# A change to a kernel

A Trainium2 kernel in Tile. Each change is traced through the code before it is run; then its result is given, and at the end why.

## The inputs

From the reference program:

~~~python
kernel_name = 'mk_seq_postln_d1_jaxref_r8_14a54f'
~~~

The reference program's inputs, by name, type and shape:

~~~text
L0_attn_hidden_states: float32 [2, 512, 512]
L0_attn_Wq: float32 [512, 4096]
L0_attn_Wk: float32 [512, 1024]
L0_attn_Wv: float32 [512, 1024]
L0_attn_Wo: float32 [4096, 512]
L0_ffn_W_base: float32 [512, 512]
L0_ffn_b_base: float32 [512]
L0_ffn_W_router: float32 [8, 512]
L0_ffn_b_router: float32 [8]
L0_ffn_lora_A: float32 [8, 512, 16]
L0_ffn_lora_B: float32 [8, 16, 512]
~~~

## The kernel

This version passes the check below. Parts that the changes do not touch are left out, as marked.

~~~python
from contextlib import ExitStack, nullcontext
import concourse.bass as bass
import concourse.tile as tile
from concourse import mybir
from concourse.masks import make_identity
from concourse._compat import with_exitstack
F32 = mybir.dt.float32
F32R = mybir.dt.float32r
F16 = mybir.dt.float16
I32 = mybir.dt.int32
BF16 = mybir.dt.bfloat16
AF = mybir.ActivationFunctionType
# ... lines 13 to 18 stand in the diff
NG = 8
# ... lines 20 to 32 stand in the diff
    tc: tile.TileContext,
    x: bass.AP,
    xt: bass.AP,
    wq: bass.AP,
    wk: bass.AP,
    wv: bass.AP,
    wo: bass.AP,
    w_base: bass.AP,
    lar_in: bass.AP,
    bias_in: bass.AP,
    lora_b: bass.AP,
    out: bass.AP,
):
    nc = tc.nc
    const = ctx.enter_context(tc.tile_pool(name="const", bufs=1))
    sb = ctx.enter_context(tc.tile_pool(name="sb", bufs=1))
    ps = ctx.enter_context(tc.tile_pool(name="ps", bufs=1, space=bass.MemoryType.PSUM))
    x_rows = x.rearrange("b (t p) d -> (b t) p d", p=P)
    out_rows = out.rearrange("b (t p) d -> (b t) p d", p=P)
# ... lines 52 to 80 stand in the diff
        return raw
    def split(hi, lo, view):
        nc.gpsimd.tensor_scalar(hi, view, 1.0, 1.0, ALU.mult, ALU.mult)
        nc.gpsimd.tensor_tensor(lo, view, f(hi), ALU.subtract)
    def split16(hi, lo, view, by, fast=False):
        if fast:
            first = nc.scalar.activation(hi, view, AF.Copy, scale=by)
        nc.gpsimd.tensor_scalar(view, view, by, 1.0, ALU.mult, ALU.mult)
        if not fast:
            first = nc.gpsimd.tensor_scalar(hi, view, 1.0, 1.0, ALU.mult, ALU.mult)
        return first.ins, nc.gpsimd.tensor_tensor(lo, view, hi, ALU.subtract).ins
    def amax(dst, view):
        nc.vector.tensor_reduce(dst, view, AX.X, ALU.max, apply_absolute_value=True)
    def total(sq, n, name, tag="pj"):
        tot = ps.tile([P, 8], F32, tag=tag, name=f"tot{name}", bufs=4 if tag == "S" else 2)
        nc.tensor.matmul(tot[:, :n], ones, sq[:, :n], start=True, stop=True)
        return tot
    def scales(sc, tot, n):
        nc.vector.tensor_scalar(
            tot[:, :n].bitcast(I32), tot[:, :n].bitcast(I32), 24, 23,
            ALU.logical_shift_right, ALU.logical_shift_left,
        )
        nc.vector.tensor_scalar(sc[:, 0, :n], tot[:, :n], 2.0**-109, 2.0 ** (64 - TOP), ALU.max, ALU.mult)
        nc.vector.reciprocal(sc[:, 1, :n], sc[:, 0, :n])
    W, SC, LAST = {}, {}, {}
    def source(g, j):
        if j < 4:
            return wq[g * HPG + j]
        if j < 6:
            return (wk, wv)[j - 4][g]
        r0 = (g * HPG + j - 6) * P
        return wo[r0 : r0 + P, :]
    def w_tile(g, j):
        shape = [P, 2, KC, P] if j < 6 else [P, 2, HID]
        tag, bufs = ("w", 12) if j < 6 else ("wo", 8)
        W[(g, j)] = sb.tile(shape, F16, tag=tag, name=f"w{g}_{j}", bufs=bufs)
        return [W[(g, j)][:, q].rearrange("p a c -> p (a c)") if j < 6 else W[(g, j)][:, q] for q in range(2)]
    def prepare(g, js, raws=None):
        if raws is None:
            raws = [load_raw(source(g, j), f"{g}_{j}", j >= 6) for j in js]
            yield
        name = f"{g}_{js[0]}"
        rows = js[0] >= 6
        n = 1 if rows else 6
        if (g, rows) not in SC:
            yield from measure(g, js, raws, name, rows, n)
        sc = SC[(g, rows)]
        for k, (j, raw) in enumerate(zip(js, raws)):
            j = 0 if rows else j
            LAST[(g, js[k])] = split16(*w_tile(g, js[k]), raw, sc[:, 1, j : j + 1], g == 0)
            if k % 2:
                yield
    def measure(g, js, raws, name, rows, n):
        mx = sb.tile([P, 8], F32, tag="mx", name=f"mx{name}", bufs=2)
        for k, (j, raw) in enumerate(zip(js, raws)):
            j = k + 1 if rows else j
            with behind(mybir.EngineType.DVE) if g > 1 and not rows else nullcontext():
                amax(mx[:, j : j + 1], raw)
            if k % 2:
                yield
        sc = sb.tile([P, 2, 8], F32, tag="sc", name=f"sc{name}", bufs=8)
        if rows:
            amax(mx[:, 0:1], mx[:, 1:5])
        sq = sb.tile([P, 8], F32, tag="sq", name=f"sq{name}", bufs=2)
        nc.scalar.activation(sq[:, :n], mx[:, :n], AF.Square)
        scales(sc, total(sq, n, name), n)
        SC[(g, rows)] = sc
        yield
    xT, XS, CK = {}, {}, {}
    def halves(tags, name, shape):
        return [sb.tile(shape, F32R, tag=t, name=f"{name}{q}", bufs=n) for q, (t, n) in enumerate(tags)]
    def x_factors(b, sc, col):
        xs = sb.tile([P, 4], F32, tag=f"xs{b}", name=f"xs{b}")
        t = sc[:, 0, col : col + 1]
        nc.vector.tensor_scalar(xs[:, 0:1], t, t, -SCALE / CUT**2, ALU.mult, ALU.mult)
        nc.vector.tensor_scalar(xs[:, 1:2], t, 1 / CUT, None, ALU.mult)
        XS[b] = (xs[:, 0:1], xs[:, 1:2], sc[:, 1, col : col + 1])
        ck = sb.tile([P, 8], F32, tag=f"ck{b}", name=f"ck{b}")
        nc.vector.tensor_scalar(
            ck[:, :6], SC[(0, False)][:, 1, :6], sc[:, 1, col : col + 1], CUT, ALU.mult, ALU.mult
# ... lines 161 to 166 left out
    def split_x(b, raws):
        xT[b] = sb.tile([P, 2, KC, S], F16, tag=f"xT{b}", name=f"xT{b}")
# ... lines 169 to 172 left out
    def load_x(b):
        for t in range(b * NT, b * NT + NT):
            acc[t] = sb.tile([P, HID], F32, tag="acc", name=f"acc{t}", bufs=8)
            sync_load(acc[t], x_rows[t])
    def mm3(dst, pairs, first=True, last=True):
        n = len(pairs)
        for j, (a, b) in enumerate(pairs):
            nc.tensor.matmul(dst, a, b, start=first and j == 0, stop=last and j == n - 1)
    def cut_psum(hi, lo, psrc, by):
        nc.scalar.activation(hi, psrc, AF.Copy, scale=by)
        return nc.vector.scalar_tensor_tensor(lo, psrc, by, hi, ALU.mult, ALU.subtract).ins
    KT, QT, VT, LM = {}, {}, {}, {}
    WR, XR = {}, {}
    def project(dst, g, b, j, chunks=range(KC)):
        pairs = []
        for c in chunks:
            if g:
                w2, x2 = W[(g, j)], xT[b]
                wh, wl, xh, xl = w2[:, 0, c, :], w2[:, 1, c, :], x2[:, 0, c, :], x2[:, 1, c, :]
            else:
                wh, wl, xh, xl = (a[:, c, :] for a in (*WR[j], *XR[b]))
            pairs += [(wh, xh), (wh, xl), (wl, xh)]
        mm3(dst, pairs, chunks[0] == 0, chunks[-1] == KC - 1)
    def cut(b, g, j):
        return CUT if g else CK[b][:, j : j + 1]
    def factors(g, b):
        lm = sb.tile([P, 8], F32, tag="lm", name=f"lm{g}_{b}", bufs=3)
        sc = SC[(g, False)]
# ... lines 201 to 211 stand in the diff
    def mul_k(g, b, tag="pj"):
        pk = pj(f"pk{g}_{b}", tag)
        project(pk, g, b, 4)
        return pk
    def end_k(g, b, pk):
        k2 = sb.tile([P, 2, S], F16, tag="K", name=f"k{g}_{b}", bufs=2)
        cut_psum(k2[:, 0, :], k2[:, 1, :], pk, cut(b, g, 4))
        KT[(g, b)] = k2
    def mul_q(g, b, h, tag="pj"):
        pq = pj(f"pq{g}_{b}_{h}", tag)
# ... lines 222 to 305 stand in the diff
    def out_factor(g, b):
        lm = LM[(g, b)]
        nc.vector.tensor_scalar(
            lm[:, 7:8], SC[(g, False)][:, 0, 5:6], XS[b][1], SC[(g, True)][:, 0, 0:1], ALU.mult, ALU.mult
        )
    def unit_c(g, b, i, first):
        o2 = OT.pop((g, b, i))
        if first:
            out_factor(g, b)
        pw = ps.tile([P, HID], F32, tag="wo", name=f"pw{g}_{b}_{i}", bufs=1)
# ... lines 316 to 322 stand in the diff
        nc.vector.scalar_tensor_tensor(a, pw, LM[(g, b)][:, 7:8], a, ALU.mult, ALU.add)
# ... lines 324 to 398 stand in the diff
        nc.vector.scalar_tensor_tensor(sup, tmp, 1.0, zc, ALU.add, ALU.is_gt, accum_out=s[:, 0:1])
        nc.vector.scalar_tensor_tensor(tmp, kk, s[:, 0:1], zc, ALU.is_equal, ALU.mult, accum_out=s[:, 1:2])
        nc.vector.reciprocal(s[:, 3:4], s[:, 0:1])
        nc.vector.tensor_scalar(s[:, 2:3], s[:, 1:2], -1.0, s[:, 3:4], ALU.add, ALU.mult)
        nc.vector.tensor_scalar(w, z, s[:, 2:3], 0.0, ALU.subtract, ALU.max)
        hw = sb.tile([P, NE, NR], F32, tag="hw", name=f"hw{t}")
        nc.vector.tensor_tensor(
            hw, pb[:, : NE * NR].rearrange("p (e r) -> p e r", e=NE),
            w.unsqueeze(2).broadcast_to([P, NE, NR]), ALU.mult,
        )
        H[t] = hw
    def lora_mid(t, last):
# ... lines 411 to 426 stand in the diff
        a = acc[t]
        st = statistics(a, f"a{t}")
# ... lines 429 to 446 stand in the diff
        yield
    def done(gen):
# ... lines 449 to 456 stand in the diff
    groups += [(g, b) for b in range(NB) for g in (NG - 2, NG - 1)]
    starts = {g: groups.index((g, 0)) for g in range(NG)}
    units = [(g, b, i if (g, b) != groups[-1] else NT - 1 - i) for g, b in groups for i in range(NT)]
    JS = (4, 0, 1, 5, 2, 3)
    ROWS = (6, 7, 8, 9)
    mx = sb.tile([P, 24], F32, tag="mx0", name="mx0")
    x_raw = [[sb.tile([P, S], F32, tag="acc", name=f"xraw{b}_{c}", bufs=8) for c in range(KC)] for b in range(NB)]
    XR[0] = halves((("base0", 1), ("base1", 1)), "xr0", [P, KC, S])
    XR[1] = halves((("xr0", 1), ("xr1", 1)), "xr1", [P, KC, S])
    w_raw, PK = {}, {}
    ET = mybir.EngineType
    def load_w(j):
        w_raw[j] = load_raw(source(0, j), f"0_{j}")
        WR[j] = halves((("w", 12), ("w", 12)), f"wr{j}_", [P, KC, P])
    def w_hi(j, copy):
        copy(WR[j][0].rearrange("p a c -> p (a c)"), w_raw[j])
    def w_lo(j, engine):
        hi, lo = (a.rearrange("p a c -> p (a c)") for a in WR[j])
        engine.tensor_tensor(lo, w_raw[j], f(hi), ALU.subtract)
    def x_hi(b, c):
        nc.scalar.copy(XR[b][0][:, c, :], x_raw[b][c])
    def x_lo(b, c, engine):
        engine.tensor_tensor(XR[b][1][:, c, :], x_raw[b][c], f(XR[b][0][:, c, :]), ALU.subtract)
    def x_max(b, c):
        amax(mx[:, 9 + 4 * b + c : 10 + 4 * b + c], x_raw[b][c])
    def w_max(j):
        amax(mx[:, j : j + 1], w_raw[j])
    def park(j, tag):
        PK[j] = pj(f"park{j}", tag)
        project(PK[j], 0, 0, j)
    def w_squares(dst, raw, tag):
# ... lines 488 to 515 stand in the diff
        park(0, "pj")
        w_hi(1, nc.scalar.copy)
        w_lo(1, nc.gpsimd)
        park(1, "PV")
        w_hi(5, nc.scalar.copy)
        w_hi(2, nc.scalar.copy)
        w_lo(2, nc.gpsimd)
        w_hi(3, nc.scalar.copy)
        w_lo(3, nc.gpsimd)
        for c in range(KC):
            x_max(0, c)
        w_max(4)
        w_max(5)
        amax(mx[:, 6:7], mx[:, 9:13])
        for j in range(4):
            w_squares(sq0[:, j : j + 1], w_raw[j], "S")
        nc.scalar.activation(sq0[:, 4:7], mx[:, 4:7], AF.Square)
        w_lo(5, nc.vector)
        tot = total(sq0, 7, "0", "S")
        park(5, "wo")
        for c in (0, 1):
            x_hi(1, c)
            x_lo(1, c, nc.gpsimd)
        sc = sb.tile([P, 2, 8], F32, tag="sc0", name="sc0")
        SC[(0, False)] = sc
        scales(sc, tot, 7)
        x_factors(0, sc, 6)
        end_k(0, 0, PK[4])
# ... lines 544 to 579 stand in the diff
            plan[u].append(gen)
    def behind_all(gen, *ins):
        while True:
            with ExitStack() as stack:
                for i in ins:
                    stack.enter_context(tc.issue_after(i))
                if next(gen, "end") == "end":
                    return
            yield
    def late_x(b, after):
        yield from behind_all(convert_x(b), *LAST[after])
    at(prepare(0, ROWS, wo_raw), 0, 0, 0)
# ... lines 592 to 622 stand in the diff
        first = b * NT
# ... lines 624 to 635 stand in the diff
        for token in TAIL.split():
            kind, t = token[0], int(token[1:])
            if kind in pieces:
                next(pieces[kind][t], None)
# ... lines 640 to 646 stand in the diff
                store(t, PA[t], stats["f", t])
    LB, LC = 1, 2
    for s in range(len(units) - NT):
        if s < len(units):
# ... lines 651 to 669 stand in the diff
            done(unit_c(*u, n % NT == 0))
# ... lines 671 to 681 stand in the diff
def _layout(inputs):
    import numpy as np
    a = {k.split("_", 2)[2]: np.asarray(v) for k, v in inputs.items()}
    def blocks(w):
        return w.reshape(KC, P, -1, P).transpose(2, 1, 0, 3)
    def rows(w):
        return w.reshape(KC, P, -1).transpose(1, 0, 2)
    x = a["hidden_states"]
    lar = np.concatenate([a["lora_A"].transpose(1, 0, 2).reshape(HID, NE * NR), a["W_router"].T], axis=1)
    out = {
        "x": x,
        "xt": x.transpose(0, 2, 1).reshape(NB, KC, P, S).transpose(0, 2, 1, 3),
        "wq": blocks(a["Wq"]),
        "wk": blocks(a["Wk"]),
        "wv": blocks(a["Wv"]),
        "wo": a["Wo"],
        "base": rows(a["W_base"].T),
        "lar": rows(lar),
        "bias": np.concatenate([a["b_base"], a["b_router"]])[None, :],
        "lora_b": a["lora_B"].reshape(NE * NR, HID),
    }
    return {k: np.ascontiguousarray(v) for k, v in out.items()}
def kernel(**inputs):
# ... lines 705 to 711 left out
    for name, a in _layout(inputs).items():
        arrays[f"in_{name}_dram"] = a
        args.append(nc.dram_tensor(f"in_{name}_dram", a.shape, _mybir.dt.from_np(a.dtype), kind="ExternalInput").ap())
    for i, (shape, dtype) in enumerate(_OUTS):
        dt = _mybir.dt.from_np(_np.dtype(dtype))
        args.append(nc.dram_tensor(f"out_{i}_dram", shape, dt, kind="ExternalOutput").ap())
# ... lines 718 to 722 left out
~~~

## The check

Each version is built for the chip and then run in the instruction-level simulator with its race detector on. The run must end, and the outputs must be finite and agree with the reference within bounds. A version can fail by a data race, a semaphore race, a deadlock, NaN or inf, wrong values, a read of memory that it has not written, or a refusal by the build. The simulator fills memory that was never written with NaN and refuses most reads of bytes that still belong to an earlier tile. Tile gives a tile its slot at its first write; tiles of one tag take their slots in the order in which the code first writes them, while other ready work may be reordered; a deadlock over slots is found when the kernel is built. The race detector takes semaphore waits and drains, with what follows from them, as order. Queue order serves between TensorE's matmuls and transposes, except in the row-tile case below; on another engine it does not order a compute instruction's write after an earlier compute instruction's read, whatever the distance. It also counts as data races, when nothing orders them, two engines on one PSUM bank and 32-partition quadrant, reads included; two matmuls from different row tiles of one tiling mode into one bank and quadrant; and two Pool instructions in which different Q7 cores both read or both write the same 16 partitions, the cores being counted from each operand's start partition. A wait on an engine's compute instruction covers its earlier compute instructions. Most reads of SBUF or PSUM bytes last written under another tensor's name are refused, padding included.

## Change 1, to the kernel above

~~~diff
--- before.py
+++ after.py
@@ -13,6 +13,7 @@
 ALU = mybir.AluOpType
 AX = mybir.AxisListType
 P = 128
+R = P // 4
 NB, S, HID = 2, 512, 512
 NT = S // P
 KC = HID // P
@@ -20,13 +21,14 @@
 HPG = 4
 NE, NR = 8, 16
 NL = NE * NR + NE
-NQ = 6
 SCALE = float(P) ** -0.5
 NEG = -1.0e30
 BIG = 3.0e38
 EPS = 1e-5
 TOP = 15
 CUT = 2.0**-18
+XTOP = 11
+HTOP = 16
 @with_exitstack
 def kernel_body(
     ctx: ExitStack,
@@ -52,29 +54,31 @@
     warm = const.tile([P, S], BF16, tag="warm", name="warm")
     nc.vector.memset(warm, 0.0)
     wps = ps.tile([P, S], F32, tag="PV", name="wps", bufs=1)
-    for j in range(10):
+    for j in range(9):
         nc.tensor.matmul(wps, warm[:, :P], warm, start=True, stop=True)
     ident = const.tile([P, P], F32, tag="ident", name="ident")
     make_identity(nc, ident)
     mask = const.tile([P, S], F32, tag="mask", name="mask")
     nc.gpsimd.memset(mask, 0.0)
-    nc.gpsimd.affine_select(
-        out=mask[:, S - P : S], in_=mask[:, S - P : S], pattern=[[-1, P]],
-        compare_op=ALU.is_ge, fill=NEG, base=0, channel_multiplier=1,
-    )
+    for h in range(HPG):
+        tri = mask[h * R : (h + 1) * R, S - R : S]
+        nc.gpsimd.affine_select(
+            out=tri, in_=tri, pattern=[[-1, R]], compare_op=ALU.is_ge, fill=NEG, base=0, channel_multiplier=1,
+        )
     cmh = const.tile([P, 1], F32, tag="cmh", name="cmh")
     nc.gpsimd.memset(cmh, -0.5)
+    ident16 = const.tile([P, P], F16, tag="ident16", name="ident16")
+    nc.gpsimd.tensor_scalar(ident16, ident, 1.0, 1.0, ALU.mult, ALU.mult)
+    vts = [const.tile([P, 5, NT, P], F16, tag=f"vt{k}", name=f"vt{k}") for k in range(2)]
+    for vt in vts:
+        nc.gpsimd.memset(vt[:, 3:], 0.0)
     ones = const.tile([P, P], F32, tag="ones", name="ones")
     nc.gpsimd.memset(ones, 1.0)
     acc = {}
     def f(ap):
         return ap.bitcast(F32)
-    hist = []
     def sync_load(dst, src):
-        with tc.issue_after(hist[-3]) if len(hist) > 2 else nullcontext():
-            return nc.sync.dma_start(dst, src)
-    def sync_transpose(dst, src):
-        hist.append(nc.sync.dma_start_transpose(dst, src).ins)
+        return nc.sync.dma_start(dst, src)
     def load_raw(src, name, rows=False):
         raw = sb.tile([P, 512], F32, tag="rawo" if rows else "raw", name=f"raw_{name}", bufs=4 if rows else 6)
         sync_load(raw, src if len(src.shape) == 2 else src.rearrange("p a c -> p (a c)"))
@@ -201,11 +205,9 @@
         first = (g, b) == (0, 0)
         engine = nc.vector if first else nc.gpsimd
         engine.tensor_scalar(lm[:, 4:5], sc[:, 0, 4:5], XS[b][0], 1.0, ALU.mult, ALU.mult)
-        step = 1 if first else HPG
-        for h in range(0, HPG, step):
-            engine.tensor_scalar(
-                lm[:, h : h + step], sc[:, 0, h : h + step], lm[:, 4:5], -(2.0**-80), ALU.mult, ALU.min
-            )
+        for h in range(HPG):
+            on = slice(h * R, (h + 1) * R)
+            engine.tensor_scalar(lm[on, 0:1], sc[on, 0, h : h + 1], lm[on, 4:5], -(2.0**-80), ALU.mult, ALU.min)
         LM[(g, b)] = lm
     def pj(name, tag="pj"):
         return ps.tile([P, S], F32, tag=tag, name=name, bufs={"pj": 2, "S": 4}.get(tag, 1))
@@ -222,84 +224,162 @@
         project(pq, g, b, h)
         return pq
     def end_q(g, b, h, pq):
-        q2 = sb.tile([P, 2, S], F16, tag="Q", name=f"q{g}_{b}_{h}", bufs=NQ)
-        QT[(g, b, h)] = q2
-        return cut_psum(q2[:, 0, :], q2[:, 1, :], pq, cut(b, g, h))
+        if h == 0:
+            QT[(g, b)] = sb.tile([P, 2, HPG * NT, HPG, R], F16, tag="Q", name=f"q{g}_{b}", bufs=2)
+        q2 = QT[(g, b)][:, :, :, h, :]
+        return cut_psum(q2[:, 0], q2[:, 1], pq.rearrange("p (j q) -> p j q", q=R), cut(b, g, h))
     def mul_v(g, b, tag="pj"):
         pv = pj(f"pvp{g}_{b}", tag)
-        project(pv, g, b, 5)
+        if not g:
+            project(pv, g, b, 5)
+            return pv
+        w2, x2 = W[(g, 5)], xT[b]
+        for t in range(NT):
+            on = slice(t * P, t * P + P)
+            pairs = []
+            for c in range(KC):
+                pairs += [(x2[:, q, c, on], w2[:, r, c, :]) for q, r in ((0, 0), (0, 1), (1, 0))]
+            mm3(pv[:, on], pairs)
         return pv
     def end_v(g, b, pv):
-        v2 = sb.tile([P, 2, S], F16, tag="V2", name=f"v2{g}_{b}")
-        cut_psum(v2[:, 0, :], v2[:, 1, :], pv, cut(b, g, 5))
-        vt = sb.tile([P, 2 * NT, P], F16, tag="VT", name=f"vt{g}_{b}", bufs=2)
-        sync_transpose(vt, v2.rearrange("p a s -> p (a s)"))
+        vt = vts[b].rearrange("p a t d -> p a (t d)")
+        dst = vt
+        if not g:
+            dst = sb.tile([P, 2, S], F16, tag="v2", name=f"v2{b}", bufs=1)
+        cut_psum(dst[:, 0, :], dst[:, 1, :], pv, cut(b, g, 5))
+        VT[(g, b)] = dst
+    def turn_v(g, b):
+        vt = vts[b]
+        if not g:
+            src = VT[(g, b)].rearrange("p a s -> p (a s)")
+            turn_blocks(vt[:, :2].rearrange("p a t d -> p (a t) d"), src)
         VT[(g, b)] = vt
+        high, low, twice, once, four = (vt[:, k] for k in range(5))
+        def copy(dst, src):
+            nc.gpsimd.tensor_scalar(dst, src, 1.0, 1.0, ALU.mult, ALU.mult)
+        r = 2 * R
+        for k in range(2):
+            copy(twice[k * r : k * r + r], high[:r])
+        copy(once[:r], low[:r])
+        copy(four[:R], high[:R])
+        copy(four[R:r], low[:R])
+        copy(four[P - R :], high[:R])
+    def turn_blocks(dst, src, tag="pj"):
+        n = dst.shape[1]
+        px = ps.tile([P, 8, P], F16, tag=tag, name="px", bufs=4 if tag == "S" else 2)
+        for k in range(n):
+            nc.tensor.transpose(px[:, k, :], src[:, k * P : (k + 1) * P], ident16)
+        nc.scalar.copy(dst, px[:, :n, :])
     def proj(g, b, j):
         if j == 4:
             factors(g, b)
             end_k(g, b, mul_k(g, b))
         elif j == 5:
             end_v(g, b, mul_v(g, b))
+            turn_v(g, b)
         else:
             end_q(g, b, j, mul_q(g, b, j))
-    PT = {}
+    PT, PH = {}, {}
     def unit_a(g, b, i, whole=True):
-        n = P * (i + 1)
-        k2, lm = KT[(g, b)], LM[(g, b)]
-        phl = sb.tile([P, 2, 2, 2, n], F16, tag="PHL", name=f"phl{g}_{b}_{i}", bufs=2)
-        pt = sb.tile([P, 2, 2, 2, i + 1, P], F16, tag="PT", name=f"pt{g}_{b}_{i}", bufs=2)
+        k2, lm, q2 = KT[(g, b)], LM[(g, b)], QT[(g, b)]
+        m = 2 * i + 1
+        nb = 4 * m + 2
+        phl = sb.tile([P, nb * P], F16, tag="PHL", name=f"phl{g}_{b}_{i}", bufs=2)
         es = []
-        st = sb.tile([P, 4, HPG], F32, tag="ast", name=f"ast{g}_{b}_{i}", bufs=3)
+        st = sb.tile([P, 4, 4], F32, tag="ast", name=f"ast{g}_{b}_{i}", bufs=3)
+        full = i * P
         def cut_p(h):
             nc.vector.reciprocal(st[:, 2, h : h + 2], st[:, 1, h : h + 2])
             nc.vector.scalar_tensor_tensor(
                 st[:, 3, h : h + 2], st[:, 2, h : h + 2], 32768.0, es[h + 1][:, :2], ALU.mult, ALU.max
             )
-            pair = h // 2
-            for j in range(2):
-                cut_psum(phl[:, pair, 0, j, :], phl[:, pair, 1, j, :], es[h + j][:, :n], st[:, 3, h + j : h + j + 1])
-            sync_transpose(
-                pt[:, pair].rearrange("p a h t q -> p (a h t) q"), phl[:, pair].rearrange("p a h n -> p (a h n)")
-            )
-        for h in range(HPG):
-            q2 = QT[(g, b, h)]
-            sc = ps.tile([P, S], F32, tag="S", name=f"s{g}_{b}_{i}_{h}", bufs=4)
-            qs = slice(i * P, (i + 1) * P)
-            mm3(sc[:, :n], [
-                (q2[:, 0, qs], k2[:, 0, :n]),
-                (q2[:, 0, qs], k2[:, 1, :n]),
-                (q2[:, 1, qs], k2[:, 0, :n]),
-            ])
+            for j in (h, h + 1):
+                src, by = es[j], st[:, 3, j : j + 1]
+                n = full + (j + 1) * R
+                p = phl[:, (j * m + (j == 3)) * P :]
+                lows = p[:, full + P :]
+                def high(dst, src):
+                    nc.scalar.activation(dst, src, AF.Copy, scale=by)
+                def low(dst, at, k):
+                    nc.vector.scalar_tensor_tensor(dst, src[:, at : at + k], by, p[:, at : at + k], ALU.mult, ALU.subtract)
+                if j > 1:
+                    if j == 2:
+                        nc.scalar.copy(
+                            p[:, : (m + 1) * P].rearrange("p (k a) -> p k a", k=2)[:, :, n:],
+                            mask[:, : 2 * R].rearrange("p (k a) -> p k a", k=2),
+                        )
+                    high(p[:, :n], src[:, :n])
+                    low(lows[:, :n], 0, n)
+                    continue
+                if j:
+                    high(p[:, :n], src[:, :n])
+                else:
+                    if i:
+                        high(p[:, :full], src[:, :full])
+                    high(
+                        p[:, full : full + 3 * R].rearrange("p (a k) -> p a k", a=3),
+                        src[:, full:n].unsqueeze(1).broadcast_to([P, 3, R]),
+                    )
+                if i:
+                    low(lows[:, :full], 0, full)
+                low(p[:, full + (3 - j) * R : full + P][:, : n - full], full, n - full)
+        for j in range(4):
+            n = full + (j + 1) * R
+            qh, ql = (q2[:, a, HPG * i + j].rearrange("p h q -> p (h q)") for a in range(2))
+            sc = ps.tile([P, S], F32, tag="S", name=f"s{g}_{b}_{i}_{j}", bufs=4)
+            mm3(sc[:, :n], [(qh, k2[:, 0, :n]), (qh, k2[:, 1, :n]), (ql, k2[:, 0, :n])])
             nc.vector.tensor_tensor_reduce(
-                out=sc[:, :n], in0=sc[:, :n], in1=mask[:, S - n :], scale=lm[:, h : h + 1], scalar=BIG,
-                op0=ALU.add, op1=ALU.min, accum_out=st[:, 0, h : h + 1],
+                out=sc[:, :n], in0=sc[:, :n], in1=mask[:, S - n :], scale=lm[:, 0:1], scalar=BIG,
+                op0=ALU.add, op1=ALU.min, accum_out=st[:, 0, j : j + 1],
             )
             nc.scalar.activation(
-                sc[:, :n], sc[:, :n], AF.Exp, bias=st[:, 0, h : h + 1], scale=-1.0, accum_out=st[:, 1, h : h + 1]
+                sc[:, :n], sc[:, :n], AF.Exp, bias=st[:, 0, j : j + 1], scale=-1.0, accum_out=st[:, 1, j : j + 1]
             )
             es.append(sc)
-            if whole and h % 2:
-                cut_p(h - 1)
-        PT[(g, b, i)] = pt
+            if whole and j % 2:
+                cut_p(j - 1)
+        PH[(g, b, i)] = phl
         yield
         if not whole:
             for h in (0, 2):
                 cut_p(h)
                 yield
+    def unit_t(g, b, i, tag="pj"):
+        phl = PH.pop((g, b, i))
+        nb = 8 * i + 6
+        PT[(g, b, i)] = pt = sb.tile([P, nb, P], F16, tag="PT", name=f"pt{g}_{b}_{i}", bufs=2)
+        for k in range(0, nb, 8):
+            n = min(nb, k + 8)
+            turn_blocks(pt[:, k:n, :], phl[:, k * P : n * P], tag)
+            yield
     OT = {}
     def unit_b(g, b, i):
         vt = VT[(g, b)]
         pt = PT.pop((g, b, i))
-        pv = ps.tile([P, HPG, P], F32, tag="PV", name=f"pv{g}_{b}_{i}")
+        pv = ps.tile([P, HPG, 4, R], F32, tag="PV", name=f"pv{g}_{b}_{i}")
+        dst = pv.rearrange("p h j q -> p j h q")
+        m = 2 * i + 1
+        def blocks(start, step):
+            return pt[:, start : start + step + 1 : step].rearrange("p j (h q) -> p j h q", q=R)
+        def three(kt, start, step):
+            vh, vl = vt[:, 0, kt, :], vt[:, 1, kt, :]
+            ph, pl = (blocks(at, step) for at in (start + kt, start + kt + i + 1))
+            return [(vh, ph), (vh, pl), (vl, ph)]
+        pairs = []
+        for kt in range(i):
+            pairs += three(kt, 0, m)
+        if i:
+            mm3(dst[:, :2], pairs, last=False)
+        twice, once, four = (vt[:, k, i, :] for k in (2, 3, 4))
+        p0, p1 = (pt[:, k, :].rearrange("p (h q) -> p h q", q=R) for k in (i, m + i))
+        mm3(dst[:, 0], [(four, p0)], i == 0, i == 0)
+        mm3(dst[:, 1], [(twice, p1), (once, p1)], i == 0)
         pairs = []
         for kt in range(i + 1):
-            vh, vl = vt[:, kt, :], vt[:, NT + kt, :]
-            ph, pl = pt[:, :, 0, :, kt, :], pt[:, :, 1, :, kt, :]
-            pairs += [(vh, ph), (vh, pl), (vl, ph)]
-        mm3(pv, pairs)
-        yield
-        o2 = sb.tile([P, 2, HPG, P], F16, tag="O", name=f"o{g}_{b}_{i}", bufs=2)
+            pairs += three(kt, 2 * m, m + 1)
+        mm3(dst[:, 2:], pairs)
+        yield
+        o2 = sb.tile([P, 2, HPG, 4, R], F16, tag="O", name=f"o{g}_{b}_{i}", bufs=2)
         cut_psum(o2[:, 0], o2[:, 1], pv, 2.0**-15)
         OT[(g, b, i)] = o2
         yield
@@ -316,7 +396,8 @@
         pairs = []
         for h in range(HPG):
             w2 = W[(g, 6 + h)]
-            pairs += [(o2[:, 0, h, :], w2[:, 0, :]), (o2[:, 0, h, :], w2[:, 1, :]), (o2[:, 1, h, :], w2[:, 0, :])]
+            oh, ol = (o2[:, a, h].rearrange("p j q -> p (j q)") for a in range(2))
+            pairs += [(oh, w2[:, 0, :]), (oh, w2[:, 1, :]), (ol, w2[:, 0, :])]
         mm3(pw, pairs)
         yield
         a = acc[b * NT + i]
@@ -324,75 +405,137 @@
         yield
     F = {}
     def ffn_setup():
-        base = [sb.tile([P, KC, HID], F32R, tag=f"base{q}", name=f"base{q}") for q in range(2)]
-        for c in range(KC):
-            raw = load_raw(w_base[:, c, :], f"base{c}")
-            diag = raw[:, c * P : (c + 1) * P]
-            nc.gpsimd.tensor_tensor(diag, diag, ident, ALU.add)
-            split(base[0][:, c, :], base[1][:, c, :], raw)
-            yield
-        lar = sb.tile([P, KC, NL], F32, tag="lar", name="lar")
-        sync_load(lar, lar_in)
-        F["base"], F["lar"] = base, lar
-        lb = sb.tile([P, 2, HID], F32R, tag="lorab", name="lorab")
-        split(lb[:, 0, :], lb[:, 1, :], load_raw(lora_b, "lorab"))
-        F["lb"] = lb
+        raw = sb.tile([P, KC, HID], F32, tag="base1", name="braw")
+        for c in range(KC):
+            sync_load(raw[:, c, :], w_base[:, c, :])
+        half = KC // 2
+        lars = [sb.tile([P, 512], F32, tag="raw", name=f"lraw{k}", bufs=6)[:, : half * NL] for k in range(2)]
+        for k, lar in enumerate(lars):
+            sync_load(lar.rearrange("p (c n) -> p c n", c=half), lar_in[:, k * half : (k + 1) * half, :])
+        lraw = load_raw(lora_b, "lorab")
         bias = sb.tile([P, HID + NE], F32, tag="ffnbias", name="ffnbias")
         sync_load(bias, bias_in.broadcast_to([P, HID + NE]))
-        F["bias"] = bias
+        sq = sb.tile([P, KC, 4], F32, tag="fsq", name="fsq")
+        nc.gpsimd.memset(sq, 0.0)
+        yield
+        def square(src, c, k):
+            nc.scalar.activation(warm[:, : src.shape[1]], src, AF.Square, accum_out=sq[:, c, k : k + 1])
+        for c in range(KC):
+            diag = raw[:, c, c * P : (c + 1) * P]
+            nc.gpsimd.tensor_tensor(diag, diag, ident, ALU.add)
+            square(raw[:, c, :], c, 0)
+            if c % 2:
+                yield
+        for k, lar in enumerate(lars):
+            square(lar, k, 1)
+        square(lraw, 0, 2)
+        square(bias[:, :HID], 0, 3)
+        yield
+        tot = ps.tile([P, 8], F32, tag="pj", name="totf", bufs=2)
+        for c in range(KC):
+            nc.tensor.matmul(tot[:, :4], ones, sq[:, c, :], start=c == 0, stop=c == KC - 1)
+        nc.vector.tensor_scalar(tot[:, :1], tot[:, :1], 1.0, 1.0, ALU.max, ALU.mult)
+        fsc = sb.tile([P, 2, 8], F32, tag="fsc", name="fsc")
+        scales(fsc, tot, 4)
+        sw, sl, se, sbias = (fsc[:, 1, k : k + 1] for k in range(4))
+        fs = sb.tile([P, 8], F32, tag="fs", name="fs")
+        kz, c1, ec, wby, eby, bby, bc, col = (fs[:, k : k + 1] for k in range(8))
+        def small(dst, src, by, k, op=ALU.mult):
+            nc.gpsimd.tensor_scalar(dst, src, by, k, op, ALU.mult)
+        small(kz, fsc[:, 0, 1:2], 2.0**-XTOP, 1.0)
+        small(wby, sl, se, 2.0**-HTOP)
+        small(bby, sbias, 2.0**10, 1.0)
+        small(wby, wby, bby, 1.0, ALU.min)
+        small(wby, wby, sw, 1.0, ALU.min)
+        small(c1, wby, 2.0**XTOP, 1.0)
+        small(ec, c1, c1, EPS)
+        small(eby, fsc[:, 0, 1:2], wby, 2.0**HTOP)
+        small(bby, wby, 2.0**18, 1.0)
+        small(bby, bby, sbias, 1.0, ALU.min)
+        iw, ie, ib = (fsc[:, 0, k : k + 1] for k in (0, 2, 3))
+        small(bc, fsc[:, 0, 1:2], ie, 2.0**HTOP)
+        small(col, ib, 2.0**-10, 1.0)
+        small(bc, bc, col, 1.0, ALU.max)
+        small(bc, bc, iw, 2.0**-18, ALU.max)
+        small(bc, bc, ib, 1.0, ALU.max)
+        small(bc, bc, c1, 1.0)
+        small(col, bc, 2.0 / P, 1.0)
+        yield
+        l2 = sb.tile([P, 2, KC * NL], F16, tag="lar", name="lar2")
+        for k, lar in enumerate(lars):
+            on = slice(k * half * NL, (k + 1) * half * NL)
+            split16(l2[:, 0, on], l2[:, 1, on], lar, sl)
+        lb = sb.tile([P, 2, HID], F16, tag="lorab", name="lorab")
+        split16(lb[:, 0], lb[:, 1], lraw, eby)
+        yield
+        row = sb.tile([P, HID], F16, tag="brow", name="brow")
+        cols = sb.tile([P, P], F16, tag="bcol", name="bcol")
+        b, low = bias[:, :HID], slice(P // 2, P)
+        nc.gpsimd.tensor_scalar(b, b, bby, 1.0, ALU.mult, ALU.mult)
+        nc.gpsimd.tensor_scalar(row, b, 1.0, 1.0, ALU.mult, ALU.mult)
+        nc.gpsimd.tensor_tensor(row[low, :], b[low, :], row[low, :], ALU.subtract)
+        nc.gpsimd.tensor_scalar(cols, ones, col, 1.0, ALU.mult, ALU.mult)
+        nc.gpsimd.tensor_scalar(b, b, bc, 1.0, ALU.mult, ALU.mult)
         kk = sb.tile([P, NE], F32, tag="karr", name="karr")
         for e in range(NE):
             nc.gpsimd.memset(kk[:, e : e + 1], float(e + 1))
-        F["k"] = kk
+        base = sb.tile([P, 2, KC, HID], F16, tag="base0", name="base")
+        F.update(base=base, lar=l2.rearrange("p a (c n) -> p a c n", c=KC), lb=lb, bias=bias, fs=fs, k=kk, row=(cols, row))
+        yield
+        for c in range(KC):
+            split16(base[:, 0, c, :], base[:, 1, c, :], raw[:, c, :], wby)
+            yield
     def behind(engine):
         return tc.issue_after(next(i for i in reversed(nc.cur_bb.bb.instructions) if i.engine == engine))
-    def statistics(src, name):
+    def statistics(src, name, eps=None):
         st = sb.tile([P, 12], F32, tag="lnst", name=f"ln{name}", bufs=4)
         nc.vector.bn_stats(st[:, 6:12], src)
         nc.vector.bn_aggr(st[:, 0:2], st[:, 6:12])
-        nc.vector.tensor_scalar(st[:, 3:4], st[:, 1:2], EPS, None, ALU.add)
+        if eps is None:
+            nc.vector.tensor_scalar(st[:, 3:4], st[:, 1:2], EPS, 4.0**-XTOP, ALU.add, ALU.mult)
+        else:
+            nc.vector.tensor_scalar(st[:, 3:4], st[:, 1:2], eps, None, ALU.add)
         with tc.high_priority():
             nc.gpsimd.tensor_tensor(st[:, 2:3], st[:, 3:4], cmh, ALU.pow)
         return st
     def normalize(dst, src, st):
         nc.vector.tensor_scalar(dst, src, st[:, 0:1], st[:, 2:3], ALU.subtract, ALU.mult)
     X = {}
-    def turn(t, last):
-        tag, bufs = ("S", 4) if last else ("pj", 2) if t == NT - 1 else ("wo", 1)
-        px = ps.tile([P, KC, P], F32, tag=tag, name=f"px{t}", bufs=bufs)
-        for c in range(KC):
-            nc.tensor.transpose(px[:, c, :], acc[t][:, c * P : (c + 1) * P], ident)
-        xf = sb.tile([P, KC, P], F32, tag="xf", name=f"xf{t}")
-        nc.scalar.copy(xf, px)
-        xh, xl = [sb.tile([P, KC, P], F32R, tag="raw", name=f"x2{t}_{q}", bufs=6) for q in range(2)]
-        nc.scalar.copy(xh, px)
-        X[t] = px, xf, xh, xl
+    def turn(t, urgent=False):
+        a = acc[t]
+        X[t] = x2 = sb.tile([P, 2 * KC, P], F16, tag="raw", name=f"x2{t}", bufs=6)
+        px = ps.tile([P, KC, P], F32, tag="S" if urgent else "pj", name=f"px{t}", bufs=4 if urgent else 2)
+        for c in range(KC):
+            nc.tensor.transpose(px[:, c, :], a[:, c * P : (c + 1) * P], ident)
+        H[t] = px
+        nc.scalar.copy(x2[:, :KC, :], px)
     def low(t):
-        px, xf, xh, xl = X[t]
-        nc.vector.tensor_tensor(xl, px, f(xh), ALU.subtract)
-    def low_pool(t):
-        px, xf, xh, xl = X[t]
-        nc.gpsimd.tensor_tensor(xl, xf, f(xh), ALU.subtract)
+        x2 = X[t]
+        nc.vector.tensor_tensor(x2[:, KC:, :], H[t], x2[:, :KC, :], ALU.subtract)
     PA, PB, H = {}, {}, {}
     def base_part(t, last):
-        base = F["base"]
-        _, _, xh, xl = X[t]
+        base, x2 = F["base"], X[t]
         PA[t] = ps.tile([P, HID], F32, tag="pj", name=f"pa{t}", bufs=2)
-        pairs = list(F["row"]) if last else []
-        for x2, r in ((xh, 0), (xh, 1), (xl, 0)):
-            pairs += [(x2[:, c, :], base[r][:, c, :]) for c in range(KC)]
+        pairs = [F["row"]] if last else []
+        for q, r in ((0, 0), (0, 1), (1, 0)):
+            pairs += [(x2[:, q * KC + c, :], base[:, r, c, :]) for c in range(KC)]
         mm3(PA[t], pairs, last=False)
     def lora_in(t, last):
         tag, bufs = ("S", 4) if last else ("pj", 2)
-        xf = X[t][1]
+        lar, x2 = F["lar"], X[t]
         PB[t] = ps.tile([P, NL], F32, tag=tag, name=f"pb{t}", bufs=bufs)
-        mm3(PB[t], [(xf[:, c, :], F["lar"][:, c, :]) for c in range(KC)])
+        pairs = []
+        for q, r in ((0, 0), (0, 1), (1, 0)):
+            pairs += [(x2[:, q * KC + c, :], lar[:, r, c, :]) for c in range(KC)]
+        mm3(PB[t], pairs)
     def route(t):
         pb, kk = PB[t], F["k"]
         r = sb.tile([P, 6, NE], F32, tag="rt", name=f"rt{t}", bufs=2)
         s = sb.tile([P, 4], F32, tag="rs", name=f"rs{t}", bufs=2)
         z, zs, zc, sup, tmp, w = (r[:, j, :] for j in range(6))
-        nc.vector.tensor_tensor(z, pb[:, NE * NR :], F["bias"][:, HID:], ALU.add)
+        nc.vector.scalar_tensor_tensor(
+            z, pb[:, NE * NR :], F["fs"][:, 0:1], F["bias"][:, HID:], ALU.mult, ALU.add
+        )
         nc.vector.max(zs, z)
         nc.vector.tensor_tensor_scan(zc, zs, zs, 0.0, ALU.add, ALU.bypass)
         nc.vector.tensor_tensor(tmp, zs, kk, ALU.mult)
@@ -411,16 +554,15 @@
         tag, bufs = ("S", 4) if last else ("pj", 2) if t == NT - 1 else ("wo", 1)
         ph = ps.tile([P, P], F32, tag=tag, name=f"phw{t}", bufs=bufs)
         nc.tensor.transpose(ph, H[t].rearrange("p e r -> p (e r)"), ident)
-        h2 = sb.tile([P, 2, P], F32R, tag="h2", name=f"h2{t}")
-        nc.scalar.copy(h2[:, 0, :], ph)
-        nc.vector.tensor_tensor(h2[:, 1, :], ph, f(h2[:, 0, :]), ALU.subtract)
+        h2 = sb.tile([P, 2, P], F16, tag="h2", name=f"h2{t}")
+        cut_psum(h2[:, 0, :], h2[:, 1, :], ph, 2.0**-HTOP)
         H[t] = h2
     def lora_part(t):
         h2, lb = H[t], F["lb"]
         pairs = [(h2[:, 0, :], lb[:, 0, :]), (h2[:, 0, :], lb[:, 1, :]), (h2[:, 1, :], lb[:, 0, :])]
         mm3(PA[t], pairs, first=False)
     def store(t, src, st):
-        y = sb.tile([P, HID], F32, tag="y", name=f"y{t}", bufs=2)
+        y = sb.tile([P, HID], F32, tag="rawo", name=f"y{t}", bufs=4)
         normalize(y, src, st)
         nc.sync.dma_start(out_rows[t], y)
     def ffn(t):
@@ -429,18 +571,22 @@
         yield
         with behind(mybir.EngineType.DVE):
             normalize(a, a, st)
-        turn(t, False)
+        turn(t)
         low(t)
-        yield
-        lora_in(t, False)
+        for _ in range(5):
+            yield
+        with behind(mybir.EngineType.PE):
+            lora_in(t, False)
         route(t)
+        yield
+        yield
         yield
         lora_mid(t, False)
         yield
         base_part(t, False)
         lora_part(t)
         nc.vector.tensor_tensor(a, PA[t], F["bias"][:, :HID], ALU.add)
-        st = statistics(a, f"b{t}")
+        st = statistics(a, f"b{t}", F["fs"][:, 2:3])
         yield
         with behind(mybir.EngineType.DVE):
             store(t, a, st)
@@ -449,8 +595,8 @@
         for _ in gen:
             pass
     live = []
-    def step_ffn(one=False):
-        for gen in live[:1] if one else live[::-1]:
+    def step_ffn():
+        for gen in list(live):
             if next(gen, "end") == "end":
                 live.remove(gen)
     groups = [(g, b) for g in range(NG - 2) for b in range(NB)]
@@ -488,28 +634,30 @@
         junk = pj("junk", tag)
         nc.scalar.activation(junk, raw, AF.Square, accum_out=dst)
     with tc.manual_schedule(engines={ET.PE, ET.DVE, ET.Activation, ET.Pool, ET.SP}):
-        nc.scalar.dma_start(x_raw[0][0], xt[0, :, 0, :])
-        load_w(4)
-        nc.scalar.dma_start(x_raw[0][2], xt[0, :, 2, :])
-        for c in (1, 3):
+        for c in range(KC):
             nc.sync.dma_start(x_raw[0][c], xt[0, :, c, :])
+            if c == 0:
+                load_w(4)
         for j in JS[1:]:
             load_w(j)
         for c in range(KC):
             nc.sync.dma_start(x_raw[1][c], xt[1, :, c, :])
         wo_raw = [load_raw(source(0, j), f"0_{j}", True) for j in ROWS]
         x0_raw = [load_raw(xt[0, :, c, :], f"x0_{c}") for c in range(KC)]
+        w1_raw = [load_raw(source(1, j), f"1_{j}") for j in JS[:2]]
         load_x(0)
         sq0 = sb.tile([P, 8], F32, tag="sq", name="sq0", bufs=2)
         sq1 = sb.tile([P, 8], F32, tag="sq", name="sq1", bufs=2)
         PK[4] = pj("park4", "pj")
         for c in range(KC):
-            hi, lo = (a[:, c, :] for a in WR[4])
-            raw = w_raw[4][:, c * P : (c + 1) * P]
             x_hi(0, c)
-            nc.gpsimd.tensor_scalar(hi, raw, 1.0, 1.0, ALU.mult, ALU.mult)
-            nc.gpsimd.tensor_tensor(lo, raw, f(hi), ALU.subtract)
             x_lo(0, c, nc.vector)
+            if c < 2:
+                n = slice(0, 1) if c == 0 else slice(1, KC)
+                hi, lo = (a[:, n, :].rearrange("p c d -> p (c d)") for a in WR[4])
+                raw = w_raw[4][:, n.start * P : n.stop * P]
+                nc.scalar.copy(hi, raw)
+                nc.vector.tensor_tensor(lo, raw, f(hi), ALU.subtract)
             project(PK[4], 0, 0, 4, [c])
         w_hi(0, nc.scalar.copy)
         w_lo(0, nc.vector)
@@ -544,36 +692,39 @@
         end_q(0, 0, 0, PK[0])
         factors(0, 0)
         end_q(0, 0, 1, PK[1])
+        park(2, "S")
         for c in (2, 3):
             x_hi(1, c)
             x_lo(1, c, nc.gpsimd)
-        park(2, "S")
+        park(3, "S")
+        for k in range(2):
+            w_squares(mx[:, 17 + k : 18 + k], wo_raw[k], "S")
         for c in range(KC):
             x_max(1, c)
         amax(mx[:, 7:8], mx[:, 13:17])
+        end_q(0, 0, 2, PK[2])
         end_v(0, 0, PK[5])
-        park(3, "S")
-        for k in range(4):
+        for k in (2, 3):
             w_squares(mx[:, 17 + k : 18 + k], wo_raw[k], "S")
         amax(sq1[:, 1:2], mx[:, 17:21])
         nc.scalar.activation(sq1[:, 0:1], mx[:, 7:8], AF.Square)
-        end_q(0, 0, 2, PK[2])
         tot = total(sq1, 2, "1")
+        end_q(0, 0, 3, PK[3])
         convert = split_x(0, x0_raw)
         next(convert)
-        end_q(0, 0, 3, PK[3])
+        turn_v(0, 0)
         sc1 = sb.tile([P, 2, 8], F32, tag="sc1", name="sc1")
         scales(sc1, tot, 2)
         SC[(0, True)] = sc1[:, :, 1:3]
         x_factors(1, sc1, 0)
         next(convert)
-        w1 = [sb.tile([P, KC, S], F32, tag=f"base{q}", name=f"w1raw{q}") for q in range(2)]
-        w1_raw = []
-        for n, j in enumerate(JS):
-            w1_raw.append(w1[n // 4][:, n % 4, :])
-            sync_load(w1_raw[n].rearrange("p (c d) -> p c d", c=KC), source(1, j))
+        w1 = sb.tile([P, KC, S], F32, tag="base0", name="w1raw")
+        for n, j in enumerate(JS[2:]):
+            w1_raw.append(w1[:, n, :])
+            sync_load(w1[:, n, :].rearrange("p (c d) -> p c d", c=KC), source(1, j))
+        load_x(1)
     def step_live():
-        step_ffn(True)
+        step_ffn()
     plan = {u: [] for u in range(-1, len(units) + 3)}
     def at(gen, *when):
         for u in when:
@@ -592,31 +743,24 @@
     at(prepare(1, JS, w1_raw), 1, 1, 1, 2, 2, 2, 3, 3)
     at(prepare(1, ROWS), 4, 5, 5, 6, 6, 7, 7)
     at(late_x(1, (1, 3)), 5, 6, 7, 7)
-    at(ffn_setup(), 12, 20, 21, 28, 29)
+    at(ffn_setup(), 20, 21, 21, 21, 21, 21, 28, 28, 29, 29, 36)
     for g in range(1, NG):
         u = NT * (starts[g] - 2) - (3 if g == NG - 2 else 0)
         if g > 1:
             at(prepare(g, JS), u - (1 if g == NG - 2 else 2), u, u, u + 1, u + 2, u + 2, u + 3, u + 3, u + 3)
         u += NT
         if g > 1:
-            at(prepare(g, ROWS), u - 1, u, u + 1, u + 2, u + 2, u + 3, u + 3)
+            at(prepare(g, ROWS), u - 2, u, u + 1, u + 2, u + 2, u + 3, u + 3)
     def advance(last=False):
         while plan.get(s):
             next(plan[s].pop(0), None)
             if not last:
                 break
-    def bias_row():
-        rows = [
-            sb.tile([P, 512], t, tag="rawo", name=f"brow{k}", bufs=4) for k, t in enumerate((F32R, F32R, F32R))
-        ]
-        bias = F["bias"][0:1, :HID]
-        split(rows[0][0:1, :], rows[1][0:1, :], bias)
-        nc.gpsimd.tensor_scalar(rows[2][0:1, :P], ones[0:1, :], 1.0, 1.0, ALU.mult, ALU.mult)
-        F["row"] = [(rows[2][0:1, :P], rows[q][0:1, :]) for q in (0, 1)]
     TAIL = """
-    n3 a7 N3 p7 q7 B7 C6 O7 x3 D6 a6 r3 C7 L3 s3 p6 q6 b7 o7 a5 D7 m3 p5 q5 h3 c7 a4 b6 d7 p4 o6
-    n7 e3 N7 q4 c6 x7 d6 b5 n6 f3 r7 l7 o5 m7 N6 s7 c5 d5 h7 x6 b4 e7 n5 o4 f7 N5 r6 L6 c4 F7 d4
-    F3 x5 s6 n4 m6 h6 L5 r5 N4 s5 e6 f6 m5 h5 F6 x4 e5 L4 r4 s4 f5 m4 h4 F5 e4 f4 F4
+    n3 a7 T7 C6 T7 N3 T7 D6 T7 B7 p7 q7 O7 X3 l3 a6 t7 r3 t7 C7 s3 t7 p6 t7 q6 b7 D7 h3 o7 m3 t6
+    a5 t6 p5 t6 c7 b6 q5 e3 d7 o6 n7 t5 a4 c6 N7 t5 p4 q4 b5 f3 X7 l7 m7 o5 r7 t4 d6 n6 s7 c5 N6
+    d5 h7 X6 n5 l6 b4 e7 o4 f7 r6 c4 N5 F7 s6 F3 X5 l5 d4 n4 m6 h6 r5 m5 s5 N4 e6 f6 h5 X4 l4 F6
+    e5 r4 s4 f5 m4 h4 F5 e4 f4 F4
     """
     def tail():
         g, b = groups[-1]
@@ -624,12 +768,14 @@
         A = {first + i: unit_a(g, b, i, False) for i in range(NT)}
         B = {first + i: unit_b(g, b, i) for i in range(NT)}
         C = {first + i: unit_c(g, b, i, i == NT - 1) for i in range(NT)}
+        T = {first + i: unit_t(g, b, i, "S") for i in range(NT)}
+        T6 = {first + NT - 1: unit_t(*groups[-2], NT - 1, "S")}
         B6 = {first + NT - 1: unit_b(*groups[-2], NT - 1)}
         C6 = {first + i: unit_c(*groups[-2], i, False) for i in (NT - 2, NT - 1)}
-        pieces = dict.fromkeys("apq", A) | dict.fromkeys("bo", B) | dict.fromkeys("cd", C)
+        pieces = dict.fromkeys("apq", A) | {"t": T, "T": T6} | dict.fromkeys("bo", B) | dict.fromkeys("cd", C)
         pieces |= dict.fromkeys("BO", B6) | dict.fromkeys("CD", C6)
         work = {
-            "l": low, "L": low_pool, "s": route, "e": lora_part, "x": lambda t: turn(t, t >= NT),
+            "l": low, "s": route, "e": lora_part, "X": lambda t: turn(t, True),
             "r": lambda t: lora_in(t, t >= NT), "m": lambda t: base_part(t, True), "h": lambda t: lora_mid(t, t >= NT),
         }
         stats = {}
@@ -640,7 +786,8 @@
             elif kind in work:
                 work[kind](t)
             elif kind in "nf":
-                stats[kind, t] = statistics(acc[t] if kind == "n" else PA[t], f"{kind}{t}")
+                src, eps = (acc[t], None) if kind == "n" else (PA[t], F["fs"][:, 2:3])
+                stats[kind, t] = statistics(src, f"{kind}{t}", eps)
             elif kind == "N":
                 normalize(acc[t], acc[t], stats["n", t])
             else:
@@ -651,19 +798,15 @@
             g, b, i = units[s]
             k = s // NT
             nx = groups[k + 1] if k + 1 < len(groups) else None
-            if s == NT:
-                load_x(1)
             done(unit_a(g, b, i))
             step_live()
+            turns = unit_t(*units[s - LB]) if s >= LB else iter(())
             if nx:
                 for j in ((4, 0), (1,), (5,), (2, 3))[i]:
+                    next(turns, None)
                     proj(*nx, j)
                     advance()
             step_live()
-        if s >= LB:
-            done(unit_b(*units[s - LB]))
-            step_live()
-            advance()
         if s >= LC:
             n = s - LC
             u = units[n]
@@ -671,11 +814,14 @@
             step_live()
             if u[0] == NG - 1 and u[2] < NT - 1:
                 live.append(ffn(u[2]))
+        if s >= LB:
+            done(turns)
+            done(unit_b(*units[s - LB]))
+            step_live()
+            advance()
         advance(True)
-        if s == len(units) - 2 * NT:
-            bias_row()
     while live:
-        step_ffn(True)
+        step_ffn()
     with tc.manual_schedule(engines={ET.PE, ET.DVE, ET.Activation, ET.Pool, ET.SP}):
         tail()
 _OUTS = [((2, 512, 512), "float32")]
~~~

### Trace

1. Hunks in order.
 - Constants: R=32, XTOP, HTOP added; NQ removed.
 - Head: 9 warm matmuls; mask triangles per 32-partition slice; ident16; two const tiles vts[0..1], F16 [128,5,4,128], planes 3 and 4 zeroed.
 - sync_load loses its ordering and the DMA transposes go.
 - factors: lm column 0 per head slice of 32 partitions.
 - Q: one tile per (g,b), tag Q, 2 slots. V: written into vts[b]. turn_v and turn_blocks: TensorE transposes through PSUM "pj"/"S".
 - unit_a: heads stacked on partitions, 32-query blocks; PHL layout. unit_t fills PT; unit_b has a new block product; unit_c takes new views.
 - ffn: F16 halves with scales fs; y moves to tag rawo.
 - Startup, plan, TAIL and main loop reordered.

2. Mask and scores. Q index `HPG * i + j` picks tokens 32(4i+j).., and `"p h q -> p (h q)"` puts head h on partitions 32h..32h+31. The triangle is in columns S-32.. of each slice; `mask[:, S - n :]` with n=128i+32(j+1) lines it up with the last 32 keys. `lm[on, 0:1]` holds head h's factor on the same 32 partitions. Consistent.

3. Is every PHL byte written before the transposes read it? With m=2i+1 there are 4m+2=8i+6 blocks.
 - i=0, j=0: high 96 columns, low 32, one block. j=1: 64 high, 64 low.
 - j=2: two blocks. n=96, so the high part leaves 96..127 open, and `[:, :, n:]` fills 32 columns of both halves with mask[:, :64], which is zero.
 - j=3: offset 3m+1=4, blocks 4 and 5.
 - i=3: m=7, j=3 starts at block 22 and takes 8; total 30=nb.
 All are covered.

4. Block algebra in unit_b. The j=0 diagonal block has rows 0-95 = three copies of high and 96-127 = low. `four` is Vh, Vl, 0, Vh by quarters, giving PhVh+PhVl+PlVh. For j=1, `twice` is Vh,Vh and `once` is Vl,0. The zeros come from `nc.gpsimd.memset(vt[:, 3:], 0.0)`, and later copies touch only the other rows. Right.

5. PSUM flags. For i>0 `dst[:, :2]` starts, then dst[:,0] and dst[:,1] accumulate without start where the bits are set; `dst[:, 2:]` starts afterwards. The Trainium skill's PSUM page says first_mm clears bits over the bank, not data; the first two columns are finished by then, so they keep their sums. For i=0 three starts on disjoint columns, each after the previous group ended. Sound. A px tile is 8×128 F16 = 2048 B, one bank, and its transposes write F16 from F16 with even runs.

6. V lifetime. Formerly `sb.tile(... tag="VT" ... bufs=2)` gave every group a fresh tile. Now `vt = vts[b]` in end_v and turn_v: one buffer per batch index, rewritten each time a group of that b is projected. Does any group's last reader come after the next write to the same b?
 - Early order is (0,0),(0,1),(1,0),(1,1)...: b alternates. While (0,1) runs, (1,0) is projected into vts[0] at i=2. unit_b of (0,0,3) runs at the end of step i=0 of (0,1), before that. Safe.
 - The end of the list is `groups += [(g, b) for b in range(NB) for g in (NG - 2, NG - 1)]`: (6,0),(7,0),(6,1),(7,1). Here b repeats.

7. Run (6,0), k=12, s=48..51, with nx=(7,0).
 - s=48, i=0: proj j=4,0; then unit_b of s=47, which is (5,1,3), on vts[1].
 - s=49, i=1: proj j=1; then unit_b(6,0,0) on vts[0], still V of group 6.
 - s=50, i=2: `((4, 0), (1,), (5,), (2, 3))[i]` gives j=5. proj(7,0,5) calls end_v, whose cut_psum overwrites vts[0] planes 0 and 1 with V of group 7, and turn_v rewrites planes 2-4. Only afterwards, at the foot of the loop, comes `done(unit_b(*units[s - LB]))` = (6,0,1).
 - s=51: unit_b(6,0,2). s=52: unit_b(6,0,3).

8. Is there a separate copy for the old group? `VT[(g, b)] = vt` stores the same tile under both keys, so VT[(6,0)] and VT[(7,0)] are one memory. unit_b(6,0,1..3) therefore multiplies probabilities of group 6 by values of group 7. Could Tile's dependencies restore the old order? They follow traced order: the write is traced first and the reads wait on it, so the wrong value is well ordered and finite. The tile is const and stays live, so no stale-slot refusal arises.

9. The same for b=1: (6,1) is followed by (7,1). proj(7,1,5) runs at i=2 of (6,1), before unit_b of (6,1,1), (6,1,2) and, in the tail, `B6` for (6,1,3). Thus three of four query blocks in both batches get four of 32 heads from the wrong KV group. These sums go through Wo into acc and the layer norm, with nothing to cancel them; an error far beyond rounding.

10. Pool on offset partitions. `copy(twice[64:128], high[:64])` writes partitions 64-127 with cores 0-3, and the affine_select slices at 32, 64 and 96 use cores 0 and 1. Overlapping bytes get dependencies from Tile. Neighbours such as `nc.gpsimd.memset(cmh, -0.5)` write those partitions with other cores and share no bytes; if the detector counts whole partitions, this would be a data race at the start. Printed lines do not settle whether waits separate them, so it stays possible.

11. Startup slots. raw has 6 slots: six w_raw, then four x0 and two w1, each waiting on releases by Act, DVE and Pool work that does not need the later SP loads. load_x(0) and load_x(1) reuse the eight acc slots of x_raw after conversion and maxima. base0 is freed by the parked projections. No cycle seen.

12. FFN names: l2, lb, row, cols, base and fs are written in ffn_setup before F.update; plan slots up to 36 precede the first ffn near the end. No unwritten read found.

13. Weighing: the shared V buffer is certain on every schedule and gives finite wrong numbers; the Pool core conflict is only possible. The forecast is a comparison failure with wrong values.

Verdict before the run: it gives wrong values (chance of passing: 6 in 100).

### Result

The version deadlocked.

~~~text
DeadlockException: Deadlock detected!
Tile px_9284 (needed by I-9285, InstMatmult from kernel.py::271) is waiting for a slot of tag 'S' of pool 'ps' (bufs=4); all of that tag's slots are held by s7_1_3_0_9259, s7_1_3_1_9265, s7_1_3_2_9271, s7_1_3_3_9277.
If the tiles on a line above must be live at the same time, raise bufs= for their tag or give some of them another tag.
  line 864, in kernel: with _tile.TileContext(nc) as tc:
~~~

## Trying a fix

The message has px_9284 waiting for one of 4 slots of tag 'S', all held by s7_1_3_0 to s7_1_3_3. In TAIL, a7 fills them; their last uses, in cut_p, come with p7 and q7. The change puts T7 before those, and T6 asks for "S". In the manual order the Activation copy of px precedes cut_p's work, so nothing frees a slot. The same slip recurs at t7 after a6, t6 after a5 and t5 after a4. These need "pj", where at most PB[3] or PA[3] holds one of two slots. t4 must keep "S": it follows q4, while PA[3] and PA[7] fill "pj". Steps 7 to 9 also found V overwritten under (6,0) and (6,1); alternating vts by position in groups keeps neighbours apart.

~~~diff
--- before.py
+++ after.py
@@ -243,5 +243,5 @@
         return pv
     def end_v(g, b, pv):
-        vt = vts[b].rearrange("p a t d -> p a (t d)")
+        vt = vts[groups.index((g, b)) % 2].rearrange("p a t d -> p a (t d)")
         dst = vt
         if not g:
@@ -250,5 +250,5 @@
         VT[(g, b)] = dst
     def turn_v(g, b):
-        vt = vts[b]
+        vt = vts[groups.index((g, b)) % 2]
         if not g:
             src = VT[(g, b)].rearrange("p a s -> p (a s)")
@@ -769,6 +769,6 @@
         B = {first + i: unit_b(g, b, i) for i in range(NT)}
         C = {first + i: unit_c(g, b, i, i == NT - 1) for i in range(NT)}
-        T = {first + i: unit_t(g, b, i, "S") for i in range(NT)}
-        T6 = {first + NT - 1: unit_t(*groups[-2], NT - 1, "S")}
+        T = {first + i: unit_t(g, b, i, "pj" if i else "S") for i in range(NT)}
+        T6 = {first + NT - 1: unit_t(*groups[-2], NT - 1)}
         B6 = {first + NT - 1: unit_b(*groups[-2], NT - 1)}
         C6 = {first + i: unit_c(*groups[-2], i, False) for i in (NT - 2, NT - 1)}
~~~

Every px in "pj" is copied out at once, and the second t5 precedes m7, so one slot is always free for it; t4 finds "S" free. No tile grows. A V buffer is rewritten only after the last unit_b of the group two places earlier. The main remaining risk is a Pool data race from the partition-offset copies, factors and mask slices, which the deadlock would have hidden; it weighs heavily but is unproven. Chance of passing: 66 in 100.

The patched version passed the check.

The run confirms that the patched version builds and meets the check, race detector included; it was not run on a chip. The patch cures both faults. The slot change and the V change ran together, so neither is proven alone, and the wrong values of steps 7 to 9 were not shown by a run. The turns `T7`, `t7`, `t6` and `t5` now share the two slots of `pj` in place of the four of `S`. At `t4` the tag `S` is not wholly free, as the try has it: `PB[7]` from `r7` still holds one slot, and three are open.

## Why change 1 failed

The rule for slots is that, where all slots of its tag are held, a tile waits until an earlier tile of its tag is released. No order of ready work helps when that release is written behind the waiting tile's own copy on the same engine, under `tc.manual_schedule`. The message gives the full tag; the order comes from `TAIL` and `cut_p`. Before the change `sync_transpose` wrote to SBUF, so these turns took no PSUM slot.

The rule for V is that Tile keeps the traced order of a write and later reads of one tile; two keys in `VT` do not make two tiles. Before the change each group's tag `VT` tile was a new one with `bufs=2`, so an older group's readers had to end before its bytes were reused.

On a chip. The build stops while the instructions are being ordered, so no program exists and nothing reaches a chip.

The trace in hindsight. No step ran `TAIL`. Step 11 covered startup slots only and wrote "No cycle seen"; step 5 measured px as one bank without counting the tag's slots. Listing the holders of `S` between `a7` and `p7` would have shown all four slots taken, with `T7` in between.

Steps 6 to 9 found a second fault that the printed order supports. The build stopped before any value was computed, so step 13 ranked it wrongly as the one met first.

Step 12 is false about `base`: only its tile is made before `F.update`, and its halves are written after it, in the last loop of `ffn_setup`. Its conclusion holds, since the eleven planned steps finish that loop before the first `ffn`.

Step 10 left a Pool data race possible. The patched version keeps those copies and mask slices and passed with the race detector on, so the check found no such race there.

To carry over. When a change moves transposes into PSUM under a tag shared with tiles held across yields, walk the hand-written token order. At each turn count the slots already held. Where none is free, check that at least one holder has no access left that is written after the turn's own work on the same in-order engine, or that depends on such work.
